# A change to a kernel

A Trainium2 kernel in Tile for eight cores. Each change is traced through the code before it is run; then its result is given, and at the end why.

## The inputs

From the reference program:

~~~python
kernel_name = 'mk_early_fusion_d1_tok_img768_r4_2d7279'
~~~

The reference program's inputs, by name, type and shape, before any split over the cores:

~~~text
x: bfloat16 [32, 3, 224, 224]
txt: bfloat16 [32, 77, 192]
L0_tok_W: bfloat16 [192, 768]
L0_tok_b: bfloat16 [192]
L0_ffn_fc1_w: bfloat16 [768, 192]
L0_ffn_fc1_b: bfloat16 [768]
L0_ffn_fc2_w: bfloat16 [192, 768]
L0_ffn_fc2_b: bfloat16 [192]
L0_ffn_gate_pair: bfloat16 [6, 2, 192]
L0_ffn_atom_in_w: bfloat16 [5, 768, 192]
L0_ffn_atom_in_b: bfloat16 [5, 768]
L0_ffn_atom_out_w: bfloat16 [5, 192, 768]
L0_ffn_atom_out_b: bfloat16 [5, 192]
L0_ffn_balance_bias: bfloat16 [6, 2]
~~~

## The kernel

This version passes the check below. Parts that the changes do not touch are left out, as marked.

~~~python
from concourse import mybir, bass
from concourse.libnrt import PhysicalAddress, get_dma_mask_from_physical, logical_to_physical_core_id
BF = mybir.dt.bfloat16
F32 = mybir.dt.float32
ALU = mybir.AluOpType
AF = mybir.ActivationFunctionType
AX = mybir.AxisListType
EPS = 1e-5
RN = 192.0 ** -0.5
NEG = -30000.0
SC = 1.0 / (192.0 ** 0.5)
ORDER = """
tok00:P0 tok01:P0 hs00:A0 tok10:P0 hs01:A0 st00:G2 st01:V0 pw00:G0 tok11:P0 hs10:A0 t2st:V0 pw01:G0 n00:V0 t2pw:G0
gh0:S0 n01:V0 gh1:S0 st10:G2 T00:P0 hs11:A0 gh3:S0 Te00:V0 T01:P0 cg0:A0 gy0:S0 st11:V0 wfc10:P0 pw10:G0 gy1:S0 Te01:A1
wfc11:P0 gh2:S0 n10:V0 pw11:G0 S1:P0 wfc1e1:A0 t2n:V0 cg0p:G0 gy3:S0 T10:P0 wfc1e0:A0 n11:V0 S0:P0 gy2:S0 mx1:V0 Te10:A1
ldw:S0 T11:P0 t2T:P0 wfc21:P0 Te11:A1 cTe:G0 t2Te:V0 mx0:V0 E1:A0 S2:P0 wfc2e1:V1 E0:A0 PT1:P0 S3:P0 mx2:V0 PTe1:A0
PT0:P0 mx3:V0 E2:A0 P1:P0 wfc20:P0 pr1:V0 PTe0:A0 cS:P0 E3:A0 PT2:P0 P0:P0 PTe2:V1 s21:A0 hb1:G0 cmx:V0 P2:P0 pr0:V0
PT3:P0 wfc2e0:A0 t2S:P0 sm1:G2 pr2:V0 waout:P0 cE:A0 s20:A0 cPT:P0 pq1:G0 cPTe:V0 t2mx:V0 PTe3:A0 cP:P0 wain:P0 s22:A0
sm0:G2 n21:V0 waoute:A0 cpr:V0 Y1:P0 pq0:G0 cs2:A0 Ye1:V1 t2E:A0 csm:V0 sm2:G2 f111:P0 tbl:A0 n20:V0 t2PT:P0 f110:P0
cpw2:G0 waine:V1 Y0:P0 P3:P0 chb:G0 Ye0:A0 cn2:V0 f112:P0 pq2:G0 cd:V0 csq:A0 f100:P0 cyx:G0 ge11:A0 t2PTe:V1 cg1:G0
f102:P0 n22:V0 ge12:A0 f101:P0 ge10:A0 pr3:V0 Y2:P0 ge00:A0 f21:P0 Ye2:V1 s23:A0 hb0:G0 ctanh:A0 ge01:A0 cg2:V0 ge02:A0
hb2:G0 cG:P0 f120:P0 ob1:A1 cGe:V0 sm3:V0 f122:P0 bc:G0 hb3:G0 ge20:A0 f121:P0 ge22:A0 f20:P0 pq3:G0 ge21:A0 send1:G0
n23:V0 t2P:P0 ob0:A1 Y3:P0 t2pr:V0 f22:P0 send0:G0 Ye3:A0 t2hb:G0 f130:P0 ob2:A1 t2pq:G0 ex:P0 ge30:A0 send2:G0 t2n2:V0
f132:P0 exg:A0 ws:V0 t2Y:P0 ge32:A0 ex2:P0 t2Ye:V0 f131:P0 exp:V0 f1t:P0 ge31:A0 get:A0 f23:P0 sendp:G0 f2t:P0 ob3:V0
send3:G0 obt:V0 sendt:G0 fin:P0 fo:V0
"""
ROWS = ("core_a", "core_b", "hbm")
def input_shard_spec():
    return {
        "x": (ROWS, None, None, None),
        "txt": (ROWS, None, None),
        "L0_ffn_atom_in_w": (None, ROWS, None),
        "L0_ffn_atom_in_b": (None, ROWS),
        "L0_ffn_atom_out_w": (None, None, ROWS),
    }
def kernel(tc, ins, outs):
    nc = tc.nc
# ... lines 38 to 43 left out
    land2 = nc.dram_tensor("land_t", [8, 68, 192], BF)
    GROUPS = [list(range(8))]
    with (
        tc.sbuf_pool(name="sb", bufs=1) as sb,
        tc.sbuf_pool(name="wk", bufs=3) as wk,
        tc.psum_pool(name="ps", bufs=8) as pp,
    ):
        def psum(shape, dtype=F32):
            return pp.tile(shape, dtype, name="pst", tag="ps")
        V, A, G, T = nc.vector, nc.scalar, nc.gpsimd, nc.tensor
        lands = [sb.tile([128, 8, 2, 192], BF, name=f"land{b}") for b in range(4)]
        PE, ACT, DVE, POOL, SP = mybir.EngineType.PE, mybir.EngineType.Activation, mybir.EngineType.DVE, mybir.EngineType.Pool, mybir.EngineType.SP
        ones = sb.tile([128, 128], BF, name="ones")
        V.memset(ones[:], 1.0)
        ident = sb.tile([128, 128], BF, name="ident")
        V.memset(ident[:], 0.0)
        pl = sb.tile([128, 8, 2, 192], BF, name="pl")
        wsb = sb.tile([96, 2, 2048], BF, name="wsb")
        txtb = sb.tile([125, 2, 192], BF, name="txtb")
        xs = sb.tile([112, 2, 4096], BF, name="xs")
        h_t2 = sb.tile([128, 192], BF, name="h_t2")
        gt = sb.tile([24, 2, 192], BF, name="gt")
        bb = sb.tile([24, 2], BF, name="bb")
        ain_s = sb.tile([96, 992], BF, name="ain_s")
        aout_s = sb.tile([96, 992], BF, name="aout_s")
        ainT = sb.tile([97, 992], BF, name="ainT")
        aoutT = sb.tile([97, 5, 192], BF, name="aoutT")
        fc1s = sb.tile([128, 1184], BF, name="fc1s")
        fc2s = sb.tile([96, 2, 768], BF, name="fc2s")
        fc1T = sb.tile([97, 2, 768], BF, name="fc1T")
        fc2T = sb.tile([128, 6, 192], BF, name="fc2T")
        b2bc = sb.tile([128, 192], BF, name="b2bc")
# ... lines 76 to 78 left out
        def load_x(b, h0, h1, eng=nc.sync):
            q, h = b // 2, b % 2
            for c in range(3):
                eng.dma_start(
                    out=xs[64 * h + 16 * c:64 * h + 16 * c + 16, q, 224 * h0:224 * h1].rearrange("p (h w) -> p h w", w=224),
                    in_=x[b, c].rearrange("(h p) w -> p h w", p=16)[:, h0:h1, :])
        for h in range(2):
            nc.gpsimd.dma_start(out=txtb[64 * h + 60:64 * h + 61], in_=tokb[None, None, :].to_broadcast([1, 2, 192]))
        G.affine_select(out=ident[:], in_=ident[:], pattern=[[-1, 128]], compare_op=ALU.not_equal, fill=1.0, base=0, channel_multiplier=1)
        for h in range(2):
            nc.gpsimd.dma_start(out=txtb[64 * h:64 * h + 60], in_=txt[h:4:2, 0:60, :].rearrange("b t d -> t b d"))
        for h0, h1 in ((0, 10), (10, 14)):
            load_x(0, h0, h1, nc.sync)
            load_x(1, h0, h1, nc.scalar)
        load_x(2, 0, 10, nc.sync)
        load_x(3, 0, 10, nc.gpsimd)
        load_x(2, 10, 14, nc.sync)
        nc.sync.dma_start(out=h_t2[:], in_=txt[:, 45:77, :])
        nc.sync.dma_start(out=gt[:], in_=gate[None].to_broadcast([4, 6, 2, 192]))
        nc.sync.dma_start(out=bb[:], in_=balb[None].to_broadcast([4, 6, 2]))
        nc.sync.dma_start(out=fc1s[:, 0:1152], in_=fc1w.rearrange("(p i) d -> p (i d)", i=6))
        nc.sync.dma_start(out=fc2s[:], in_=fc2w.rearrange("(k p) h -> p k h", p=96))
        nc.sync.dma_start(out=fc1T[96:97, 1, :].rearrange("o (i p) -> o i p", i=6), in_=fc1b[None].rearrange("o (p i) -> o i p", i=6))
        nc.sync.dma_start(out=b2bc[:], in_=fc2b[None].to_broadcast([128, 192]))
        V.memset(pl[:, 0:7].bitcast(F32), 0.0)
        V.memset(wsb[:].rearrange("p k (a f) -> p k a f", a=2)[:, :, :, 768:1024].bitcast(F32), 0.0)
        for k in range(2):
            V.tensor_copy(wsb[:, k, 1024:1792], wsb[:, k, 0:768])
        e0 = sb.tile([128, 128], BF, name="e0")
        V.memset(e0[:], 0.0)
        for h in range(2):
            G.affine_select(out=e0[:], in_=e0[:], pattern=[[0, 128]], compare_op=ALU.not_equal, fill=1.0, base=-60 - 64 * h, channel_multiplier=1)
        zero = sb.tile([128, 128], BF, name="zero")
        V.memset(zero[:], 0.0)
        mR = sb.tile([128, 128], BF, name="mR")
        G.affine_select(out=mR[:], in_=zero[:], pattern=[[-1, 128]], compare_op=ALU.is_ge, fill=NEG, base=0, channel_multiplier=1)
        def sub_mask(name, P, blk, nb, lo=0):
            t = sb.tile([P, P], BF, name=name)
            G.affine_select(out=t[:].rearrange("p (b n) -> p b n", b=nb), in_=mR[0:P, 0:P].rearrange("p (b n) -> p b n", b=nb),
                            pattern=[[blk, nb], [0, blk]], compare_op=ALU.is_ge, fill=NEG, base=blk - 1, channel_multiplier=-1)
            if lo:
                G.memset(t[:].rearrange("p (b n) -> p b n", b=nb)[:, :, 0:lo], NEG)
            return t
        mRc = sub_mask("mRc", 24, 6, 4)
        e1 = sb.tile([128, 128], BF, name="e1")
# ... lines 124 to 128 left out
        gsend = sb.tile([128, 4, 24], BF, name="gsend")
        V.memset(gsend[:], 0.0)
        hid = sb.tile([97, 384], BF, name="hid")
        yv = [sb.tile([128, 2, 224], BF, name=f"yv{b}") for b in range(4)]
        yvt = sb.tile([128, 224], BF, name="yvt")
        yvc = sb.tile([24, 194], BF, name="yvc")
# ... lines 135 to 139 left out
        y2s = [sb.tile([128, 2, 224], BF, name=f"y2s{b}") for b in range(4)]
        y2st = sb.tile([128, 224], BF, name="y2st")
        for t in y2s:
            V.memset(t[:, :, 192:224], 0.0)
        V.memset(y2st[:, 192:224], 0.0)
        V.memset(ain_s[:, 960:992], 0.0)
        V.memset(aout_s[:, 960:992], 0.0)
        V.memset(fc1s[:, 1152:1184], 0.0)
        V.memset(ainT[0:96, 960:992], 0.0)
        y2T = [sb.tile([97, 2, 256], BF, name=f"y2T{b}") for b in range(4)]
        y2Tt = sb.tile([97, 2, 68], BF, name="y2Tt")
        perm = [[sb.tile([128, 128], BF, name=f"perm{j}{tt}") for tt in range(2)] for j in range(2)]
        sel = sb.tile([128, 68], BF, name="sel")
        load_x(3, 10, 14, nc.gpsimd)
        G.memset(pl[:, 7].bitcast(F32), 0.0)
        parts = sb.tile([128, 2, 192], BF, name="parts")
        ev = sb.tile([128, 4, 8, 24], BF, name="ev")
        WT = sb.tile([128, 16, 192], BF, name="WT")
        warm_in = sb.tile([128, 2], F32, name="warm_in")
        V.memset(warm_in[:], 0.0)
        nh = sb.tile([128, 2], F32, name="nh")
        V.memset(nh[:], -0.5)
        ph = sb.tile([128, 2], F32, name="ph")
        V.memset(ph[:], 0.5)
        def warm():
            w = psum([128, 512])
            for _ in range(8):
                T.matmul(w[:].rearrange("p (a b) -> p a b", a=4), lhsT=ones[:], rhs=ones[:, None, :].to_broadcast([128, 4, 128]), start=True, stop=True)
            V.memset(parts[:].bitcast(F32), 0.0)
            A.activation(warm_in[:, 1:2], warm_in[:, 0:1], AF.Exp)
        def w_tok():
            for g in range(4):
                pw_ps = psum([128, 4, 192], BF)
                for u in range(4):
                    pw = 4 * g + u
                    for k in range(2):
                        T.transpose(pw_ps[:, u, 96 * k:96 * k + 96], wsb[:, k, pw:pw + 2033:16], ident[0:96, 0:96])
                V.tensor_copy(WT[:, 4 * g:4 * g + 4, :], pw_ps[:])
        def hot(n):
            w = psum([128, 512])
            for _ in range(n):
                T.matmul(w[:].rearrange("p (a b) -> p a b", a=4), lhsT=ones[:], rhs=ones[:, None, :].to_broadcast([128, 4, 128]), start=True, stop=True)
        C, S, ST = {}, {}, {}
        ITEMS = [(it[:-3], it[-2], int(it[-1])) for it in ORDER.split()]
        OPT = {name: o for name, _, o in ITEMS}
        def stage(*names):
            def deco(fn):
                for nm_ in names:
                    ST[nm_[0]] = lambda e, a=nm_[1:]: fn(*a, e)
                return fn
            return deco
        def evict(e, dst, src):
            (A.copy if e == "A" else V.tensor_copy)(dst, src)
        def ln_tiles(key, n):
            S["ln", key] = tuple(sb.tile([128, n], F32, name=f"ln{key}_{u}") for u in range(4))
        junk = sb.tile([128, 192], BF, name="junk")
        def ln_sums(key, j, src, P, dst=None):
            su, q = S["ln", key][0:2]
            if dst is not None:
                A.activation(dst, src, AF.Copy, accum_out=su[:P, j:j + 1])
            A.activation(junk[:P], src, AF.Square, scale=RN, accum_out=q[:P, j:j + 1])
        def ln_mid(key, P, srcs, o):
            su, q, m, t = (a[:P] for a in S["ln", key])
            n = q.shape[1]
            if o == 0:
                st = sb.tile([128, n, 6], F32, name=f"st{key}")
                mv = sb.tile([128, n, 2], F32, name=f"mv{key}")
                for j in range(n):
                    V.bn_stats(st[:P, j], srcs[j])
                for j in range(n):
                    V.bn_aggr(mv[:P, j], st[:P, j])
                V.tensor_scalar(q[:, :, None], mv[:P, :, 1:2], EPS, None, ALU.add)
                S["mean", key] = [mv[:P, j, 0:1] for j in range(n)]
                return
            S["mean", key] = [m[:, j:j + 1] for j in range(n)]
            if o == 1:
                V.tensor_scalar(m, su, 1.0 / 192, None, ALU.mult)
                V.scalar_tensor_tensor(t, su, 1.0 / 192 ** 2, su, ALU.mult, ALU.mult)
                V.tensor_tensor(q, q, t, ALU.subtract)
                V.tensor_scalar(q, q, 0.0, EPS, ALU.max, ALU.add)
            else:
                G.tensor_scalar(m, su, 1.0 / 192, None, ALU.mult)
                G.tensor_tensor(t, m, m, ALU.mult)
                G.tensor_tensor(q, q, t, ALU.subtract)
                G.tensor_scalar(q, q, 0.0, EPS, ALU.max, ALU.add)
        def ln_pow(key, P):
            q = S["ln", key][1][:P]
            G.tensor_tensor(q, q, nh[:P, 0:q.shape[1]], ALU.pow)
        def normalize(dst, src, key, j, P):
            V.tensor_scalar(dst, src, S["mean", key][j], S["ln", key][1][:P, j:j + 1], ALU.subtract, ALU.mult)
        def rowmax_neg(src, dst):
            V.tensor_reduce(dst, src, AX.X, ALU.max, negate=True)
        @stage(("wfc10", 0), ("wfc11", 1))
        def _(k, e):
            p = psum([128, 6, 128], BF)
            for i in range(6):
                o = 192 * i + 96 * k
                T.transpose(p[:, i, :], fc1s[:, o:o + 128], ident[:])
            S["wfc1", k] = p
        @stage(("wfc1e0", 0), ("wfc1e1", 1))
        def _(k, e):
            evict(e, fc1T[0:96, k, :], S["wfc1", k][0:96].rearrange("p i c -> p (i c)"))
        @stage(("wfc20", 0), ("wfc21", 3))
        def _(i0, e):
            p = psum([128, 3, 192], BF)
            for i in range(3):
                for k in range(2):
                    T.transpose(p[:, i, 96 * k:96 * k + 96], fc2s[:, k, i0 + i:768:6], ident[0:96, 0:96])
            S["wfc2", i0] = p
        @stage(("wfc2e0", 0), ("wfc2e1", 3))
        def _(i0, e):
            evict(e, fc2T[:, i0:i0 + 3, :], S["wfc2", i0][:])
        @stage(("wain", ain_s), ("waout", aout_s))
        def _(src, e):
            p = psum([128, 10, 96], BF)
            for a in range(10):
                T.transpose(p[:, a, :], src[:, 96 * a:96 * a + 128], ident[0:96, 0:96])
            S["w", id(src)] = p
        @stage(("waine",))
        def _(e):
            evict(e, ainT[0:96, 0:960].rearrange("p (a d) -> p a d", a=10), S["w", id(ain_s)][0:96])
        @stage(("waoute",))
        def _(e):
            evict(e, aoutT[0:96].rearrange("p a (k d) -> p (a k) d", k=2), S["w", id(aout_s)][0:96])
        yx = sb.tile([24, 2, 98], BF, name="yxc")
        hcs = sb.tile([24, 192], F32, name="hc")
        h2c = sb.tile([24, 192], F32, name="h2c")
        h2cb = sb.tile([24, 192], BF, name="h2cb")
        yf = sb.tile([24, 192], F32, name="yfc")
        rg = sb.tile([24, 2], F32, name="rgc")
        ry = sb.tile([24, 1], F32, name="ryc")
        dt = sb.tile([24, 2], F32, name="dtc")
        dd = sb.tile([24, 6], F32, name="ddc")
        junkc = sb.tile([24, 192], F32, name="junkc")
        ln_tiles("c2", 1)
        @stage(*[(f"gh{b}", b) for b in range(4)])
        def _(b, e):
            nc.sync.dma_start(out=hcs[6 * b:6 * b + 6], in_=hs[b][0:6, 0, :])
        @stage(*[(f"gy{b}", b) for b in range(4)])
        def _(b, e):
            nc.sync.dma_start(out=yvc[6 * b:6 * b + 6, 0:193], in_=yv[b][0:6, 0, 0:193])
        @stage(("csm",))
        def _(e):
            ln_mid("c2", 24, [h2c[:]], OPT["csm"])
        @stage(("cpw2", "c2"))
        def _(key, e):
            ln_pow(key, 24)
        @stage(("cS",))
        def _(e):
            s = C["s"] = psum([24, 24])
            T.matmul(s[:], lhsT=ident[0:24, 0:24], rhs=mRc[:], start=True, stop=False)
            for k in range(2):
                T.matmul(s[:], lhsT=yTc[:, k, :], rhs=yTc[:, k, :], start=False, stop=(k == 1))
        yTc = sb.tile([96, 2, 24], BF, name="yTc")
        @stage(("cTe",))
        def _(e):
            for q in range(2):
                G.tensor_copy(yTc[:].rearrange("p k (q h n) -> p k q h n", q=2, h=2)[:, :, q], yT[q][:, :, :, 0:6])
        nmc = sb.tile([24, 1], F32, name="nmc")
        Pc = sb.tile([24, 24], BF, name="Pc")
        PTc = sb.tile([24, 24], BF, name="PTc")
        rsc = sb.tile([24, 1], F32, name="rsc")
        @stage(("cmx",))
        def _(e):
            rowmax_neg(C["s"][:], nmc[:])
            V.tensor_scalar(nmc[:], nmc[:], SC, None, ALU.mult)
        @stage(("cE",))
        def _(e):
            A.activation(Pc[:], C["s"][:], AF.Exp, bias=nmc[:], scale=SC)
        @stage(("cPT",))
        def _(e):
            C["pt"] = psum([24, 24], BF)
            T.transpose(C["pt"][:], Pc[:], ident[0:24, 0:24])
        @stage(("cPTe",))
        def _(e):
            V.tensor_copy(PTc[:], C["pt"][:])
        @stage(("cP",))
        def _(e):
            C["pv"] = psum([24, 193])
            T.matmul(C["pv"][:], lhsT=PTc[:], rhs=yvc[:, 0:193], start=True, stop=True)
        @stage(("cpr",))
        def _(e):
            pv = C["pv"]
            V.reciprocal(rsc[:], pv[:, 192:193])
            V.scalar_tensor_tensor(h2c[:], pv[:, 0:192], rsc[:], hcs[:], ALU.mult, ALU.add, accum_out=S["ln", "c2"][0][:24, 0:1])
        @stage(("cs2",))
        def _(e):
            if OPT["csm"]:
                ln_sums("c2", 0, h2c[:], 24)
        @stage(("chb",))
        def _(e):
            G.tensor_copy(h2cb[:], h2c[:])
        @stage(("cn2",))
        def _(e):
            normalize(yf[:], h2c[:], "c2", 0, 24)
        @stage(("cyx",))
        def _(e):
            G.tensor_copy(yx[:, :, 0:96], yf[:].rearrange("p (k f) -> p k f", k=2))
        @stage(("csq",))
        def _(e):
            A.activation(junk[:24], yf[:], AF.Square, accum_out=ry[:])
        @stage(("cg0",))
        def _(e):
            for r in range(2):
                A.activation(junk[:24], gt[:, r, :], AF.Square, accum_out=rg[:, r:r + 1])
        @stage(("cg0p",))
        def _(e):
            G.tensor_scalar(rg[:], rg[:], 1e-24, None, ALU.max)
            G.tensor_tensor(rg[:], rg[:], nh[0:24, 0:2], ALU.pow)
        @stage(("cd",))
        def _(e):
            for r in range(2):
                V.scalar_tensor_tensor(junkc[:], yf[:], 1.0, gt[:, r, :], ALU.mult, ALU.mult, accum_out=dt[:, r:r + 1])
        @stage(("cg1",))
        def _(e):
            G.tensor_scalar(ry[:], ry[:], 1e-24, None, ALU.max)
            G.tensor_tensor(ry[:], ry[:], nh[0:24, 0:1], ALU.pow)
            G.tensor_tensor(dt[:], dt[:], rg[:], ALU.mult)
            G.tensor_tensor(dt[:], dt[:], ry[:].to_broadcast([24, 2]), ALU.mult)
            G.tensor_tensor(dt[:], dt[:], bb[:], ALU.add)
            G.tensor_tensor(dd[:, 0:1], dt[:, 0:1], dt[:, 1:2], ALU.subtract)
        @stage(("ctanh",))
        def _(e):
            A.activation(dd[:, 2:3], dd[:, 0:1], AF.Tanh, scale=0.5)
        @stage(("cg2",))
        def _(e):
            V.scalar_tensor_tensor(dd[:, 1:2], dd[:, 2:3], -1.0, dd[:, 2:3], ALU.mult, ALU.max)
            V.tensor_scalar(dd[:, 3:4], dd[:, 1:2], 0.5, 0.5, ALU.mult, ALU.add)
            V.scalar_tensor_tensor(yx[:, 0, 96:97], dd[:, 0:1], 0.0, dd[:, 3:4], ALU.is_ge, ALU.mult)
            V.scalar_tensor_tensor(yx[:, 0, 97:98], dd[:, 0:1], 0.0, dd[:, 3:4], ALU.is_lt, ALU.mult)
        @stage(("cG",))
        def _(e):
            pt2 = C["G"] = psum([98, 4, 24], BF)
            for k in range(2):
                T.transpose(pt2[0:96, 2 + k, :], h2cb[:, 96 * k:96 * k + 96], ident[0:24, 0:24])
            for k in range(2):
                T.transpose(pt2[0:98, k, :], yx[:, k, :], ident[0:24, 0:24])
        @stage(("cGe",))
        def _(e):
            V.tensor_copy(gsend[0:98, 0:2, :], C["G"][0:98, 0:2, :])
            V.tensor_copy(gsend[0:96, 2:4, :], C["G"][0:96, 2:4, :])
        yT = [sb.tile([96, 2, 2, 256], BF, name=f"yTq{q}") for q in range(2)]
        yTt = sb.tile([96, 2, 128], BF, name="yTt")
        hs = [sb.tile([128, 2, 192], F32, name=f"hs{b}") for b in range(4)]
        h2 = [sb.tile([128, 2, 192], F32, name=f"h2_{b}") for b in range(4)]
        h2b = [sb.tile([128, 2, 192], BF, name=f"h2b_{b}") for b in range(4)]
        h2t = sb.tile([128, 192], F32, name="h2t")
        h2bt = sb.tile([128, 192], BF, name="h2bt")
        nms = [sb.tile([128, 2], F32, name=f"nm{b}") for b in range(5)]
        rss = [sb.tile([128, 2, 1], F32, name=f"rs{b}") for b in range(5)]
        Ps = [sb.tile([128, 384], BF, name=f"P{b}") for b in range(5)]
        PTs = [sb.tile([128, 3, 128], BF, name=f"PT{b}") for b in range(5)]
        QJ = [(q, j) for q in range(2) for j in range(2)]
# ... lines 393 to 399 left out
        def _(q, j, e):
            s0 = 2048 * j
            hp = [psum([128, 192]) for _ in range(2)]
            for pw in range(16):
                for h in range(2):
                    T.matmul(hp[h][:], lhsT=xs[64 * h:64 * h + 48, q, s0 + pw:s0 + 2048:16], rhs=WT[64 * h:64 * h + 48, pw, :],
                             start=(pw == 0), stop=False, tile_position=(64 * h, 0))
            for h in range(2):
                T.matmul(hp[h][:], lhsT=(e0, e1)[j][64 * h:64 * h + 61, :], rhs=txtb[64 * h:64 * h + 61, q, :], start=False, stop=True, tile_position=(64 * h, 0))
            S["hp", q, j] = hp
        @stage(*[(f"hs{q}{j}", q, j) for q, j in QJ])
        def _(q, j, e):
            for h in range(2):
                if OPT[f"st{q}{j}"]:
                    ln_sums(f"k{q}{j}", h, S["hp", q, j][h][:], 128, hs[2 * q + h][:, j, :])
                else:
                    A.copy(hs[2 * q + h][:, j, :], S["hp", q, j][h][:])
        @stage(*[(f"st{q}{j}", q, j) for q, j in QJ])
        def _(q, j, e):
            ln_mid(f"k{q}{j}", 128, [t[:] for t in S["hp", q, j]], OPT[f"st{q}{j}"])
        @stage(*[(f"pw{q}{j}", q, j) for q, j in QJ])
        def _(q, j, e):
            ln_pow(f"k{q}{j}", 128)
        @stage(*[(f"n{q}{j}", q, j) for q, j in QJ])
        def _(q, j, e):
            for h in range(2):
                normalize(yv[2 * q + h][:, j, 0:192], hs[2 * q + h][:, j, :], f"k{q}{j}", h, 128)
        @stage(*[(f"T{q}{j}", q, j) for q, j in QJ])
        def _(q, j, e):
            pt = S["T", q, j] = psum([128, 2, 2, 128], BF)
            for h in range(2):
                for k in range(2):
                    T.transpose(pt[:, k, h, :], yv[2 * q + h][:, j, 96 * k:96 * k + 128], ident[:])
        @stage(*[(f"Te{q}{j}", q, j) for q, j in QJ])
        def _(q, j, e):
            evict(e, yT[q][:, :, :, 128 * j:128 * j + 128], S["T", q, j][0:96])
        @stage(*[(f"S{b}", b) for b in range(4)])
        def _(b, e):
            y = yT[b // 2][:, :, b % 2, :]
            s = S["s", b] = psum([128, 384])
            T.matmul(s[:, 0:128], lhsT=ident[:], rhs=mR[:], start=True, stop=False)
            for k in range(2):
                T.matmul(s[:, 0:128], lhsT=y[:, k, 0:128], rhs=y[:, k, 0:128], start=False, stop=(k == 1))
            T.matmul(s[:, 128:384], lhsT=y[:, 0, 128:256], rhs=y[:, 0, :], start=True, stop=False)
            T.matmul(s[:, 256:384], lhsT=ident[:], rhs=mR[:], start=False, stop=False)
            T.matmul(s[:, 128:384], lhsT=y[:, 1, 128:256], rhs=y[:, 1, :], start=False, stop=True)
        @stage(*[(f"mx{b}", b) for b in range(4)])
        def _(b, e):
            s, nm = S["s", b], nms[b]
            rowmax_neg(s[:, 0:128], nm[:, 0:1])
            rowmax_neg(s[:, 128:384], nm[:, 1:2])
            V.tensor_scalar(nm[:], nm[:], SC, None, ALU.mult)
        @stage(*[(f"E{b}", b) for b in range(4)])
        def _(b, e):
            s, nm, P = S["s", b], nms[b], Ps[b]
            A.activation(P[:, 0:128], s[:, 0:128], AF.Exp, bias=nm[:, 0:1], scale=SC)
            A.activation(P[:, 128:384], s[:, 128:384], AF.Exp, bias=nm[:, 1:2], scale=SC)
        @stage(*[(f"PT{b}", b) for b in range(4)], ("t2PT", 4))
        def _(b, e):
            pt = S["pt", b] = psum([128, 3, 128], BF)
            for i in range(3):
                T.transpose(pt[:, i, :], Ps[b][:, 128 * i:128 * i + 128], ident[:])
        @stage(*[(f"PTe{b}", b) for b in range(4)], ("t2PTe", 4))
        def _(b, e):
            evict(e, PTs[b][:], S["pt", b][:])
        @stage(*[(f"P{b}", b) for b in range(4)])
        def _(b, e):
            pv = S["pv", b] = psum([128, 2, 193])
            T.matmul(pv[:, 0, :], lhsT=PTs[b][:, 0, :], rhs=yv[b][:, 0, 0:193], start=True, stop=True)
            for i in range(2):
                T.matmul(pv[:, 1, :], lhsT=PTs[b][:, 1 + i, :], rhs=yv[b][:, i, 0:193], start=(i == 0), stop=(i == 1))
        @stage(*[(f"pr{b}", b) for b in range(4)])
        def _(b, e):
            pv = S["pv", b]
            V.reciprocal(rss[b][:], pv[:, :, 192:193])
            for j in range(2):
                V.scalar_tensor_tensor(h2[b][:, j, :], pv[:, j, 0:192], rss[b][:, j], hs[b][:, j, :], ALU.mult, ALU.add, accum_out=S["ln", f"b{b}"][0][:, j:j + 1])
        @stage(*[(f"s2{b}", b) for b in range(4)])
        def _(b, e):
            if OPT[f"sm{b}"]:
                for j in range(2):
                    ln_sums(f"b{b}", j, h2[b][:, j, :], 128)
        @stage(*[(f"sm{b}", b) for b in range(4)])
        def _(b, e):
            ln_mid(f"b{b}", 128, [h2[b][:, j, :] for j in range(2)], OPT[f"sm{b}"])
        @stage(*[(f"pq{b}", b) for b in range(4)])
        def _(b, e):
            ln_pow(f"b{b}", 128)
        @stage(*[(f"hb{b}", b) for b in range(4)])
        def _(b, e):
            G.tensor_tensor(h2b[b][:], h2[b][:], b2bc[:, None, :].to_broadcast([128, 2, 192]), ALU.add)
        @stage(*[(f"n2{b}", b) for b in range(4)])
        def _(b, e):
            for j in range(2):
                normalize(y2s[b][:, j, 0:192], h2[b][:, j, :], f"b{b}", j, 128)
        @stage(*[(f"Y{b}", b) for b in range(4)])
        def _(b, e):
            pt = S["Y", b] = psum([128, 2, 256], BF)
            for j in range(2):
                for k in range(2):
                    T.transpose(pt[:, k, 128 * j:128 * j + 128], y2s[b][:, j, 96 * k:96 * k + 128], ident[:])
        @stage(*[(f"Ye{b}", b) for b in range(4)])
        def _(b, e):
            evict(e, y2T[b][0:96], S["Y", b][0:96])
        @stage(("t2st",))
        def _(e):
            st = sb.tile([128, 6], F32, name="stt2")
            S["mvt"] = sb.tile([128, 2], F32, name="mvt2")
            V.bn_stats(st[:], h_t2[:])
            V.bn_aggr(S["mvt"][:], st[:])
            V.tensor_scalar(S["ln", "t"][1][:], S["mvt"][:, 1:2], EPS, None, ALU.add)
        @stage(("t2pw",))
        def _(e):
            q = S["ln", "t"][1]
            G.tensor_tensor(q[:], q[:], nh[:, 0:1], ALU.pow)
        @stage(("t2n",))
        def _(e):
            V.tensor_scalar(yvt[:, 0:192], h_t2[:], S["mvt"][:, 0:1], S["ln", "t"][1][:], ALU.subtract, ALU.mult)
        @stage(("t2T",))
        def _(e):
            pt = S["T", "t"] = psum([128, 2, 128], BF)
            for k in range(2):
                T.transpose(pt[:, k, :], yvt[:, 96 * k:96 * k + 128], ident[:])
        @stage(("t2Te",))
        def _(e):
            V.tensor_copy(yTt[:], S["T", "t"][0:96])
        @stage(("t2S",))
        def _(e):
            s = S["s", 4] = psum([128, 384])
            for k in range(2):
                T.matmul(s[:, 256:384], lhsT=yTt[:, k, :], rhs=yTt[:, k, :], start=(k == 0), stop=False)
            T.matmul(s[:, 256:384], lhsT=ident[:], rhs=mR2[:], start=False, stop=True)
            for k in range(2):
                for b in range(4):
                    T.matmul(s[32 * b:32 * b + 32, 0:256], lhsT=yTt[:, k, 32 * b:32 * b + 32], rhs=yT[b // 2][:, k, b % 2, :],
                             start=(k == 0), stop=(k == 1), tile_position=(0, 32 * b))
        @stage(("t2mx",))
        def _(e):
            nm = nms[4]
            rowmax_neg(S["s", 4][:], nm[:, 0:1])
            V.tensor_scalar(nm[:, 0:1], nm[:, 0:1], SC, None, ALU.mult)
        @stage(("t2E",))
        def _(e):
            A.activation(Ps[4][:], S["s", 4][:], AF.Exp, bias=nms[4][:, 0:1], scale=SC)
        @stage(("t2P",))
        def _(e):
            pv = S["pv", 4] = psum([128, 193])
            T.matmul(pv[:], lhsT=PTs[4][:, 2, :], rhs=yvt[:, 0:193], start=True, stop=False)
            for tt in range(2):
                for b in range(4):
                    T.matmul(pv[32 * b:32 * b + 32, :], lhsT=PTs[4][:, tt, 32 * b:32 * b + 32], rhs=yv[b][:, tt, 0:193],
                             start=False, stop=(tt == 1), tile_position=(0, 32 * b))
        @stage(("t2pr",))
        def _(e):
            pv = S["pv", 4]
            st = sb.tile([128, 6], F32, name="stt3")
            S["mvt3"] = sb.tile([128, 2], F32, name="mvt3")
            V.reciprocal(rss[4][:, 0], pv[:, 192:193])
            V.scalar_tensor_tensor(h2t[:], pv[:, 0:192], rss[4][:, 0], h_t2[:], ALU.mult, ALU.add)
            V.bn_stats(st[:], h2t[:])
            V.bn_aggr(S["mvt3"][:], st[:])
            V.tensor_scalar(S["ln", "t2"][1][:], S["mvt3"][:, 1:2], EPS, None, ALU.add)
        @stage(("t2pq",))
        def _(e):
            q = S["ln", "t2"][1]
            G.tensor_tensor(q[:], q[:], nh[:, 0:1], ALU.pow)
        @stage(("t2hb",))
        def _(e):
            G.tensor_tensor(h2bt[:], h2t[:], b2bc[:], ALU.add)
        @stage(("t2n2",))
        def _(e):
            V.tensor_scalar(y2st[:, 0:192], h2t[:], S["mvt3"][:, 0:1], S["ln", "t2"][1][:], ALU.subtract, ALU.mult)
        @stage(("t2Y",))
        def _(e):
            pt = S["Y", "t"] = psum([128, 2, 128], BF)
            for k in range(2):
                T.transpose(pt[:, k, :], y2st[:, 96 * k:96 * k + 128], ident[:])
        @stage(("t2Ye",))
        def _(e):
            for k in range(2):
                evict(e, y2Tt[0:96, k, :].rearrange("p (b n) -> p b n", b=4), S["Y", "t"][0:96, k, :].rearrange("p (b n) -> p b n", b=4)[:, :, 15:32])
        ob = [sb.tile([128, 2, 192], BF, name=f"ob{b}") for b in range(4)]
        ob2 = sb.tile([68, 192], BF, name="obt")
        gm = [sb.tile([128, 6, 256], BF, name=f"gm{b}") for b in range(4)]
        gmt = sb.tile([128, 6, 68], BF, name="gmt")
        def ffn1(key, N, yy, i0, per):
            f = S["f", key] = psum([128, per, N])
            for i in range(per):
                for k in range(2):
                    K = 96 + k
                    T.matmul(f[:, i, :], lhsT=fc1T[0:K, k, 128 * (i0 + i):128 * (i0 + i) + 128], rhs=yy[0:K, k, :], start=(k == 0), stop=(k == 1))
        BI = [(b, i) for b in range(4) for i in range(3)]
        @stage(*[(f"f1{b}{i}", b, i) for b, i in BI])
        def _(b, i, e):
            ffn1((b, i), 256, y2T[b], 2 * i, 2)
        @stage(*[(f"ge{b}{i}", b, i) for b, i in BI])
        def _(b, i, e):
            A.activation(gm[b][:, 2 * i:2 * i + 2, :], S["f", (b, i)][:], AF.Gelu)
        @stage(("f1t",))
        def _(e):
            ffn1("t", 68, y2Tt, 0, 6)
        @stage(("get",))
        def _(e):
            A.activation(gmt[:], S["f", "t"][:], AF.Gelu)
        @stage(("tbl",))
        def _(e):
            A.activation(warm_in[:, 1:2], warm_in[:, 0:1], AF.Gelu)
        @stage(*[(f"f2{b}", b) for b in range(4)])
        def _(b, e):
            o = S["o", b] = psum([128, 2, 192])
            for j in range(2):
                for tt in range(2):
                    T.matmul(o[:, j, :], lhsT=perm[j][tt][:], rhs=h2b[b][:, tt, :], start=(tt == 0), stop=False)
                for i in range(6):
                    T.matmul(o[:, j, :], lhsT=gm[b][:, i, j:j + 255:2], rhs=fc2T[:, i, :], start=False, stop=(i == 5))
        @stage(*[(f"ob{b}", b) for b in range(4)])
        def _(b, e):
            evict(e, ob[b][:], S["o", b][:])
        @stage(("f2t",))
        def _(e):
            o = S["o", "t"] = psum([68, 192])
            T.matmul(o[:], lhsT=sel[:], rhs=h2bt[:], start=True, stop=False)
            for i in range(6):
                T.matmul(o[:], lhsT=gmt[:, i, :], rhs=fc2T[:, i, :], start=False, stop=(i == 5))
        @stage(("obt",))
        def _(e):
            V.tensor_copy(ob2[:], S["o", "t"][:])
        evt = ev[:].rearrange("p k r (b n) -> p k (r b) n", n=6)
        ws = sb.tile([128, 2, 2], F32, name="ws")
        @stage(("ex",))
        def _(e):
            tw = C["tw"] = psum([128, 2, 2])
            for n in range(6):
                p0 = 32 * (n % 4)
                T.matmul(tw[p0:p0 + 32, n // 4, :], lhsT=evt[:, 0, :, n], rhs=ident[:, 96:98], start=True, stop=True, tile_position=(0, p0))
            hp = C["hx"] = psum([128, 384])
            sets = [(0, slice(0, 2), 0), (1, slice(2, 4), 64), (2, slice(4, 6), 128), (3, slice(0, 5, 2), 192), (4, slice(1, 6, 2), 288)]
            for a, sl, o in sets:
                n = 64 if a < 3 else 96
                for k in range(2):
                    K = 96 + k
                    T.matmul(hp[:, o:o + n], lhsT=ainT[0:K, 192 * a + 96 * k:192 * a + 96 * k + 128], rhs=evt[0:K, k, :, sl].rearrange("p i n -> p n i"), start=(k == 0), stop=(k == 1))
        @stage(("ws",))
        def _(e):
            V.tensor_copy(ws[:, 0, :], C["tw"][:, 0, :])
            V.tensor_copy(ws[0:64, 1, :], C["tw"][0:64, 1, :])
        @stage(("exg",))
        def _(e):
            A.activation(hid[0:96], C["hx"][0:96], AF.Gelu)
        @stage(("ex2",))
        def _(e):
            pA = psum([128, 2, 192])
            pB = psum([64, 2, 192])
            for n in range(6):
                left = n // 2
                right = 3 + n % 2
                lcol = left * 64 + (n % 2) * 32
                rcol = 192 + (n % 2) * 96 + (n // 2) * 32
                tgt = pA if n < 4 else pB
                p0 = 32 * (n % 4)
                for r, (col, dst) in enumerate(((lcol, right), (rcol, left))):
                    T.matmul(tgt[p0:p0 + 32, r, :], lhsT=hid[0:97, col:col + 32], rhs=aoutT[0:97, dst, :], start=True, stop=True, tile_position=(0, p0))
            C["pAB"] = ((pA, 128), (pB, 64))
        @stage(("exp",))
        def _(e):
            tmp = [sb.tile([128, 192], F32, name=f"ext{t}") for t in range(2)]
            for t, (pt, P) in enumerate(C["pAB"]):
                V.tensor_scalar(tmp[t][0:P], pt[0:P, 0, :], ws[0:P, t, 0:1], None, ALU.mult)
            for t, (pt, P) in enumerate(C["pAB"]):
                V.scalar_tensor_tensor(parts[0:P, t, :], pt[0:P, 1, :], ws[0:P, t, 1:2], tmp[t][0:P], ALU.mult, ALU.add)
        @stage(("fin",))
        def _(e):
            f = C["fin"] = psum([128, 2, 192])
            ff = f[:].rearrange("p a b -> p (a b)")
            T.matmul(ff, lhsT=ident[:], rhs=parts[:].rearrange("p a b -> p (a b)"), start=True, stop=False)
            for n in range(6):
                p0 = 32 * (n % 4)
                for k in range(2):
                    T.matmul(f[p0:p0 + 32, n // 4, 96 * k:96 * k + 96], lhsT=evt[0:96, 2 + k, :, n], rhs=ident[0:96, 0:96], start=False, stop=False, tile_position=(0, p0))
            for r in range(1, 8):
                T.matmul(ff, lhsT=ident[:], rhs=pl[:, r].rearrange("p a b -> p (a b)"), start=False, stop=(r == 7))
        @stage(("fo",))
        def _(e):
            f = C["fin"]
            fo = sb.tile([128, 2, 192], BF, name="fo")
            V.tensor_copy(fo[:, 0, :], f[:, 0, :])
            V.tensor_copy(fo[0:64, 1, :], f[0:64, 1, :])
            nc.scalar.dma_start(out=out[:, 0:4, :].rearrange("i n d -> n i d"), in_=fo[:, 0, :])
            nc.scalar.dma_start(out=out[:, 4:6, :].rearrange("i n d -> n i d"), in_=fo[0:64, 1, :])
        def consts2():
            for j in range(2):
                for tt in range(2):
                    V.memset(perm[j][tt][:, 64 - 64 * tt:128 - 64 * tt], 0.0)
                    V.tensor_copy(perm[j][tt][:, 64 * tt:64 * tt + 64], ident[:, j:j + 127:2])
            V.tensor_copy(sel[:].rearrange("p (b n) -> p b n", b=4), ident[:].rearrange("p (b n) -> p b n", b=4)[:, :, 15:32])
            V.memset(hid[96:97], 0.125)
            for t in y2T + [y2Tt]:
                V.memset(t[96:97, 1, :], 1.0)
            V.memset(yx[:, 1, 96:97], 1.0)
            V.memset(yx[:, 1, 97:98], 0.0)
            V.memset(ainT[96:97, :], 0.0)
        @stage(("ldw",))
        def _(e):
            nc.sync.dma_start(out=ain_s[:, 0:960].rearrange("p (a d) -> p a d", a=5), in_=ainw.rearrange("a h d -> h a d"))
            nc.sync.dma_start(out=aout_s[:, 0:960].rearrange("p (a d) -> p a d", a=10), in_=aoutw.rearrange("a (k p) h -> p (a k) h", p=96))
            nc.sync.dma_start(out=ainT[96:97, 0:960].rearrange("p (a k d) -> p a k d", a=5, k=2)[:, :, 1, :], in_=ainb[None])
            nc.sync.dma_start(out=aoutT[96:97], in_=aoutb[None])
        with tc.collective(replica_groups=GROUPS, shared_outs=[ev[:], pl[:]] + [l[:] for l in lands] + [land2[:]], sems=8) as cc:
            def to_rank0(sem, pairs, acq, stores, own=()):
                for arm in tc.SwitchCoreId([POOL, SP], n=128):
                    me = arm.logical % 8
                    base = arm.logical - me
                    def ph_(r):
                        return logical_to_physical_core_id(base + r, arm.node_id_4, trn_type="TRN2")
                    tgt = ph_(0)
                    if me:
                        pa = PhysicalAddress.from_phys(tgt, node_id=arm.node_id_4)
                        mask = get_dma_mask_from_physical(arm.pa.phys, tgt)
                        for dst, src in pairs(me):
                            cc.remote_dma(dst, src, remote_sem=sem, pid=pa.pnc, routing_id=pa.rid, dma_engine_mask=mask, local_sem=cc.sems[7])
                    else:
                        for o, i in own:
                            nc.sync.dma_start(out=o, in_=i)
                        cc.wait_entry_barrier(synchronizes=acq)
                        tot = sum(bin(get_dma_mask_from_physical(ph_(r), tgt)).count("1") for r in range(1, 8))
                        cc.wait_inc(sem, tot * len(pairs(1)), acquire=acq)
                        for o, i in stores:
                            nc.sync.dma_start(out=o, in_=i)
            def bcast():
                inc = cc.remote_dma_broadcast_einops(ev[:], gsend[:], remote_sem=cc.sems[0], repeat="R p k f -> S p k R f")
                cc.wait_inc(cc.sems[0], inc, acquire=[ev[:]])
            def send_parts():
                to_rank0(cc.sems[1], lambda me: [(pl[:, me], parts[:])], [pl[:]], [])
            def send(b):
                if b == "t":
                    to_rank0(cc.sems[6], lambda me: [(land2[me], ob2[:])], [land2[:]],
                             [(out[4:32, 256:273, :].rearrange("b t d -> b (t d)"),
                               land2[1:8].rearrange("r (b t) d -> (r b) (t d)", b=4))],
                             [(out[0:4, 256:273, :], ob2[:])])
                    return
                to_rank0(cc.sems[2 + b],
                         lambda me: [(lands[b][:, me].rearrange("p a d -> p (a d)"), ob[b][:].rearrange("p a d -> p (a d)"))],
                         [lands[b][:]],
                         [(out[4 + b:32:4, 6:256, :].rearrange("r (p a) d -> p r (a d)", a=2), lands[b][3:128, 1:8].rearrange("p r a d -> p r (a d)"))],
                         [(out[b, 6:256, :].rearrange("(p a) d -> p (a d)", a=2), ob[b][3:128].rearrange("p a d -> p (a d)"))])
            def settle():
                srcs = [parts[:], ob2[:]] + [o[:] for o in ob]
                for arm in tc.SwitchCoreId([POOL, SP], n=128):
                    me = arm.logical % 8
                    if me:
                        tgt = logical_to_physical_core_id(arm.logical - me, arm.node_id_4, trn_type="TRN2")
                        n = bin(get_dma_mask_from_physical(arm.pa.phys, tgt)).count("1")
                        cc.wait_inc(cc.sems[7], n * len(srcs), acquire_for_writing=srcs, block_collective=True)
            ST["bc"] = lambda e: bcast()
            ST["sendp"] = lambda e: send_parts()
            for b in (0, 1, 2, 3, "t"):
                ST[f"send{b}"] = lambda e, b=b: send(b)
# ... lines 757 to 764 left out
~~~

## The check

Each version is built for the chip and then run in the instruction-level simulator with its race detector on. The run must end, and the outputs must be finite and agree with the reference within bounds. A version can fail by a data race, a semaphore race, a deadlock, NaN or inf, wrong values, a read of memory that it has not written, or a refusal by the build. The simulator fills memory that was never written with NaN and refuses most reads of bytes that still belong to an earlier tile. Tile gives a tile its slot at its first write; tiles of one tag take their slots in the order in which the code first writes them, while other ready work may be reordered; a deadlock over slots is found when the kernel is built.

## Change 1, to the kernel above

~~~diff
--- before.py
+++ after.py
@@ -10,19 +10,19 @@
 NEG = -30000.0
 SC = 1.0 / (192.0 ** 0.5)
 ORDER = """
-tok00:P0 tok01:P0 hs00:A0 tok10:P0 hs01:A0 st00:G2 st01:V0 pw00:G0 tok11:P0 hs10:A0 t2st:V0 pw01:G0 n00:V0 t2pw:G0
-gh0:S0 n01:V0 gh1:S0 st10:G2 T00:P0 hs11:A0 gh3:S0 Te00:V0 T01:P0 cg0:A0 gy0:S0 st11:V0 wfc10:P0 pw10:G0 gy1:S0 Te01:A1
-wfc11:P0 gh2:S0 n10:V0 pw11:G0 S1:P0 wfc1e1:A0 t2n:V0 cg0p:G0 gy3:S0 T10:P0 wfc1e0:A0 n11:V0 S0:P0 gy2:S0 mx1:V0 Te10:A1
-ldw:S0 T11:P0 t2T:P0 wfc21:P0 Te11:A1 cTe:G0 t2Te:V0 mx0:V0 E1:A0 S2:P0 wfc2e1:V1 E0:A0 PT1:P0 S3:P0 mx2:V0 PTe1:A0
-PT0:P0 mx3:V0 E2:A0 P1:P0 wfc20:P0 pr1:V0 PTe0:A0 cS:P0 E3:A0 PT2:P0 P0:P0 PTe2:V1 s21:A0 hb1:G0 cmx:V0 P2:P0 pr0:V0
-PT3:P0 wfc2e0:A0 t2S:P0 sm1:G2 pr2:V0 waout:P0 cE:A0 s20:A0 cPT:P0 pq1:G0 cPTe:V0 t2mx:V0 PTe3:A0 cP:P0 wain:P0 s22:A0
-sm0:G2 n21:V0 waoute:A0 cpr:V0 Y1:P0 pq0:G0 cs2:A0 Ye1:V1 t2E:A0 csm:V0 sm2:G2 f111:P0 tbl:A0 n20:V0 t2PT:P0 f110:P0
-cpw2:G0 waine:V1 Y0:P0 P3:P0 chb:G0 Ye0:A0 cn2:V0 f112:P0 pq2:G0 cd:V0 csq:A0 f100:P0 cyx:G0 ge11:A0 t2PTe:V1 cg1:G0
-f102:P0 n22:V0 ge12:A0 f101:P0 ge10:A0 pr3:V0 Y2:P0 ge00:A0 f21:P0 Ye2:V1 s23:A0 hb0:G0 ctanh:A0 ge01:A0 cg2:V0 ge02:A0
-hb2:G0 cG:P0 f120:P0 ob1:A1 cGe:V0 sm3:V0 f122:P0 bc:G0 hb3:G0 ge20:A0 f121:P0 ge22:A0 f20:P0 pq3:G0 ge21:A0 send1:G0
-n23:V0 t2P:P0 ob0:A1 Y3:P0 t2pr:V0 f22:P0 send0:G0 Ye3:A0 t2hb:G0 f130:P0 ob2:A1 t2pq:G0 ex:P0 ge30:A0 send2:G0 t2n2:V0
-f132:P0 exg:A0 ws:V0 t2Y:P0 ge32:A0 ex2:P0 t2Ye:V0 f131:P0 exp:V0 f1t:P0 ge31:A0 get:A0 f23:P0 sendp:G0 f2t:P0 ob3:V0
-send3:G0 obt:V0 sendt:G0 fin:P0 fo:V0
+tok00:P0 tok01:P0 hs00:A0 tok10:P0 hs01:A0 st00:V1 st01:V0 pw00:G0 tok11:P0 hs10:A0 t2st:V0 pw01:G0 n00:V0 t2pw:G0
+gh1:S0 cg0:A0 n01:V0 gh3:S0 st10:G2 T00:P0 gh0:S0 t2n:V0 hs11:A0 T01:P0 Te00:V0 gy0:S0 wfc11:P0 Te01:A1 pw10:G0 st11:V0
+gy1:S0 wfc10:P0 gh2:S0 S1:P0 wfc1e0:A0 n10:V0 pw11:G0 wfc20:P0 mx1:V0 wfc1e1:A0 gy3:S0 S0:P0 cg0p:G0 gy2:S0 n11:V0
+t2T:P0 T10:P0 E1:A0 ldw:S0 wfc21:P0 mx0:V0 Te10:A1 PT1:P0 T11:P0 wfc2e0:A0 PTe1:V1 cTe:G0 Te11:V0 P1:P0 E0:A0 t2Te:V0
+S2:P0 pr1:V0 wfc2e1:A0 PT0:P0 S3:P0 PTe0:A0 mx2:V0 hb1:G0 s21:A0 P0:P0 mx3:V0 cS:P0 E2:A0 t2S:P0 sm1:G2 cmx:V0 E3:A0
+pr0:V0 PT2:P0 PTe2:A0 pq1:G0 PT3:P0 t2mx:V0 waout:P0 cE:A0 s20:A0 hb0:G0 cPT:P0 P2:P0 n21:V0 t2E:A0 cPTe:V0 sm0:G2
+pr2:V0 Y1:P0 PTe3:A0 cP:P0 t2PT:P0 waoute:A0 P3:P0 Ye1:V1 wain:P0 pq0:G0 pr3:V0 s22:A0 f112:P0 hb2:G0 f111:P0 n20:V0
+s23:A0 tbl:A0 sm2:G2 cpr:V0 Y0:P0 f110:P0 cs2:A0 t2PTe:V1 Ye0:A0 csm:V0 t2P:P0 pq2:G0 ge11:A0 waine:V1 f100:P0 ge10:A0
+cpw2:G0 f101:P0 n22:V0 ge12:A0 hb3:G0 f102:P0 cn2:V0 cd:V0 Y2:P0 csq:A0 chb:G0 f21:P0 ge02:A0 t2pr:V0 cg1:G0 Ye2:A0
+ge00:A0 f120:P0 sm3:V0 ob1:A1 f121:P0 t2pq:G0 ctanh:A0 ge01:A0 f122:P0 cg2:V0 cyx:G0 ge20:A0 pq3:G0 t2n2:V0 cG:P0 f20:P0
+ge21:A0 cGe:V0 n23:V0 bc:G0 ge22:A0 send1:G0 t2hb:G0 Y3:P0 ob0:A1 f22:P0 Ye3:A0 send0:G0 t2Y:P0 f130:P0 ob2:A1 t2Ye:V0
+f131:P0 send2:G0 ge30:A0 f132:P0 ge31:A0 f1t:P0 ge32:A0 get:A0 ex:P0 f2t:P0 ws:V0 exg:A0 ex2:P0 obt:V0 f2B:P0 sendt:G0
+exa:A0 exp:V0 f23:P0 obB:V0 sendp:G0 fin0:P0 ob3:V0 send3:G0 fin:P0 fo:V0
 """
 ROWS = ("core_a", "core_b", "hbm")
 def input_shard_spec():
@@ -57,7 +57,7 @@
         V.memset(ones[:], 1.0)
         ident = sb.tile([128, 128], BF, name="ident")
         V.memset(ident[:], 0.0)
-        pl = sb.tile([128, 8, 2, 192], BF, name="pl")
+        pl = sb.tile([96, 8, 2, 192], BF, name="pl")
         wsb = sb.tile([96, 2, 2048], BF, name="wsb")
         txtb = sb.tile([125, 2, 192], BF, name="txtb")
         xs = sb.tile([112, 2, 4096], BF, name="xs")
@@ -152,7 +152,7 @@
         sel = sb.tile([128, 68], BF, name="sel")
         load_x(3, 10, 14, nc.gpsimd)
         G.memset(pl[:, 7].bitcast(F32), 0.0)
-        parts = sb.tile([128, 2, 192], BF, name="parts")
+        parts = sb.tile([96, 2, 192], BF, name="parts")
         ev = sb.tile([128, 4, 8, 24], BF, name="ev")
         WT = sb.tile([128, 16, 192], BF, name="WT")
         warm_in = sb.tile([128, 2], F32, name="warm_in")
@@ -165,7 +165,6 @@
             w = psum([128, 512])
             for _ in range(8):
                 T.matmul(w[:].rearrange("p (a b) -> p a b", a=4), lhsT=ones[:], rhs=ones[:, None, :].to_broadcast([128, 4, 128]), start=True, stop=True)
-            V.memset(parts[:].bitcast(F32), 0.0)
             A.activation(warm_in[:, 1:2], warm_in[:, 0:1], AF.Exp)
         def w_tok():
             for g in range(4):
@@ -604,17 +603,17 @@
         @stage(("tbl",))
         def _(e):
             A.activation(warm_in[:, 1:2], warm_in[:, 0:1], AF.Gelu)
-        @stage(*[(f"f2{b}", b) for b in range(4)])
-        def _(b, e):
-            o = S["o", b] = psum([128, 2, 192])
-            for j in range(2):
+        @stage(*[(f"f2{b}", b, (0, 1)) for b in range(3)], ("f23", 3, (0,)), ("f2B", 3, (1,)))
+        def _(b, js, e):
+            o = S["o", b, js[-1]] = psum([128, 2, 192])
+            for j in js:
                 for tt in range(2):
                     T.matmul(o[:, j, :], lhsT=perm[j][tt][:], rhs=h2b[b][:, tt, :], start=(tt == 0), stop=False)
                 for i in range(6):
                     T.matmul(o[:, j, :], lhsT=gm[b][:, i, j:j + 255:2], rhs=fc2T[:, i, :], start=False, stop=(i == 5))
-        @stage(*[(f"ob{b}", b) for b in range(4)])
-        def _(b, e):
-            evict(e, ob[b][:], S["o", b][:])
+        @stage(*[(f"ob{b}", b, 0, 2) for b in range(3)], ("ob3", 3, 0, 1), ("obB", 3, 1, 2))
+        def _(b, a, z, e):
+            evict(e, ob[b][:, a:z, :], S["o", b, z - 1][:, a:z, :])
         @stage(("f2t",))
         def _(e):
             o = S["o", "t"] = psum([68, 192])
@@ -625,13 +624,13 @@
         def _(e):
             V.tensor_copy(ob2[:], S["o", "t"][:])
         evt = ev[:].rearrange("p k r (b n) -> p k (r b) n", n=6)
-        ws = sb.tile([128, 2, 2], F32, name="ws")
+        ws = sb.tile([96, 2, 2], F32, name="ws")
         @stage(("ex",))
         def _(e):
             tw = C["tw"] = psum([128, 2, 2])
             for n in range(6):
-                p0 = 32 * (n % 4)
-                T.matmul(tw[p0:p0 + 32, n // 4, :], lhsT=evt[:, 0, :, n], rhs=ident[:, 96:98], start=True, stop=True, tile_position=(0, p0))
+                p0 = 32 * (n // 2)
+                T.matmul(tw[p0:p0 + 32, n % 2, :], lhsT=evt[:, 0, :, n], rhs=ident[:, 96:98], start=True, stop=True, tile_position=(0, p0))
             hp = C["hx"] = psum([128, 384])
             sets = [(0, slice(0, 2), 0), (1, slice(2, 4), 64), (2, slice(4, 6), 128), (3, slice(0, 5, 2), 192), (4, slice(1, 6, 2), 288)]
             for a, sl, o in sets:
@@ -641,51 +640,49 @@
                     T.matmul(hp[:, o:o + n], lhsT=ainT[0:K, 192 * a + 96 * k:192 * a + 96 * k + 128], rhs=evt[0:K, k, :, sl].rearrange("p i n -> p n i"), start=(k == 0), stop=(k == 1))
         @stage(("ws",))
         def _(e):
-            V.tensor_copy(ws[:, 0, :], C["tw"][:, 0, :])
-            V.tensor_copy(ws[0:64, 1, :], C["tw"][0:64, 1, :])
+            V.tensor_copy(ws[:], C["tw"][0:96])
         @stage(("exg",))
         def _(e):
             A.activation(hid[0:96], C["hx"][0:96], AF.Gelu)
         @stage(("ex2",))
         def _(e):
-            pA = psum([128, 2, 192])
-            pB = psum([64, 2, 192])
+            C["px"] = [psum([96, 2, 192]) for _ in range(2)]
             for n in range(6):
                 left = n // 2
                 right = 3 + n % 2
                 lcol = left * 64 + (n % 2) * 32
                 rcol = 192 + (n % 2) * 96 + (n // 2) * 32
-                tgt = pA if n < 4 else pB
-                p0 = 32 * (n % 4)
+                tgt = C["px"][n % 2]
+                p0 = 32 * (n // 2)
                 for r, (col, dst) in enumerate(((lcol, right), (rcol, left))):
                     T.matmul(tgt[p0:p0 + 32, r, :], lhsT=hid[0:97, col:col + 32], rhs=aoutT[0:97, dst, :], start=True, stop=True, tile_position=(0, p0))
-            C["pAB"] = ((pA, 128), (pB, 64))
+        ext = [sb.tile([96, 192], F32, name=f"ext{t}") for t in range(2)]
+        @stage(("exa",))
+        def _(e):
+            A.activation(ext[1][:], C["px"][1][:, 0, :], AF.Copy, scale=ws[:, 1, 0:1])
         @stage(("exp",))
         def _(e):
-            tmp = [sb.tile([128, 192], F32, name=f"ext{t}") for t in range(2)]
-            for t, (pt, P) in enumerate(C["pAB"]):
-                V.tensor_scalar(tmp[t][0:P], pt[0:P, 0, :], ws[0:P, t, 0:1], None, ALU.mult)
-            for t, (pt, P) in enumerate(C["pAB"]):
-                V.scalar_tensor_tensor(parts[0:P, t, :], pt[0:P, 1, :], ws[0:P, t, 1:2], tmp[t][0:P], ALU.mult, ALU.add)
+            V.tensor_scalar(ext[0][:], C["px"][0][:, 0, :], ws[:, 0, 0:1], None, ALU.mult)
+            for t in range(2):
+                V.scalar_tensor_tensor(parts[:, t, :], C["px"][t][:, 1, :], ws[:, t, 1:2], ext[t][:], ALU.mult, ALU.add)
+        @stage(("fin0",))
+        def _(e):
+            f = C["fin"] = psum([96, 2, 192])
+            T.matmul(f[:].rearrange("p a b -> p (a b)"), lhsT=ident[0:96, 0:96], rhs=parts[:].rearrange("p a b -> p (a b)"), start=True, stop=False)
+            for n in range(6):
+                p0 = 32 * (n // 2)
+                for k in range(2):
+                    T.matmul(f[p0:p0 + 32, n % 2, 96 * k:96 * k + 96], lhsT=evt[0:96, 2 + k, :, n], rhs=ident[0:96, 0:96], start=False, stop=False, tile_position=(0, p0))
         @stage(("fin",))
         def _(e):
-            f = C["fin"] = psum([128, 2, 192])
-            ff = f[:].rearrange("p a b -> p (a b)")
-            T.matmul(ff, lhsT=ident[:], rhs=parts[:].rearrange("p a b -> p (a b)"), start=True, stop=False)
-            for n in range(6):
-                p0 = 32 * (n % 4)
-                for k in range(2):
-                    T.matmul(f[p0:p0 + 32, n // 4, 96 * k:96 * k + 96], lhsT=evt[0:96, 2 + k, :, n], rhs=ident[0:96, 0:96], start=False, stop=False, tile_position=(0, p0))
+            ff = C["fin"][:].rearrange("p a b -> p (a b)")
             for r in range(1, 8):
-                T.matmul(ff, lhsT=ident[:], rhs=pl[:, r].rearrange("p a b -> p (a b)"), start=False, stop=(r == 7))
+                T.matmul(ff, lhsT=ident[0:96, 0:96], rhs=pl[:, r].rearrange("p a b -> p (a b)"), start=False, stop=(r == 7))
         @stage(("fo",))
         def _(e):
-            f = C["fin"]
-            fo = sb.tile([128, 2, 192], BF, name="fo")
-            V.tensor_copy(fo[:, 0, :], f[:, 0, :])
-            V.tensor_copy(fo[0:64, 1, :], f[0:64, 1, :])
-            nc.scalar.dma_start(out=out[:, 0:4, :].rearrange("i n d -> n i d"), in_=fo[:, 0, :])
-            nc.scalar.dma_start(out=out[:, 4:6, :].rearrange("i n d -> n i d"), in_=fo[0:64, 1, :])
+            fo = sb.tile([96, 2, 192], BF, name="fo")
+            V.tensor_copy(fo[:], C["fin"][:])
+            nc.scalar.dma_start(out=out[:, 0:6, :].rearrange("i (n a) d -> n i (a d)", a=2), in_=fo[:].rearrange("p a d -> p (a d)"))
         def consts2():
             for j in range(2):
                 for tt in range(2):
~~~

### Trace

**Step 1: the hunks, in order.**
- ORDER is rewritten. `st00` goes from G2 to V1, several evictions change engine, and `f2B`, `obB`, `exa` and `fin0` are new. The sends now run 1, 0, 2, t, p, 3.
- `pl` goes from 128 to 96 partitions.
- `parts` goes from 128 to 96 partitions.
- `warm` loses the memset of `parts`.
- The `f2`/`ob` stages: b=3 is split by j into two PSUM tiles, keyed `S["o", b, js[-1]]`.
- `ws` becomes [96, 2, 2]. In `ex`, `tw` uses p0 = 32*(n//2) and column n%2.
- The `ws` copy becomes a single copy of `tw[0:96]`.
- `ex2` fills two [96, 2, 192] tiles `C["px"]`.
- `exa` is an ACT copy with scale, `ext` is hoisted, and `exp` is rewritten.
- `fin` is split into `fin0` and `fin`. `fo` is 96 rows with one store.

**Step 2: does every ORDER item follow the items that feed it?** The build-time dictionaries need their writer to be traced first.
- Head: `hs00` precedes `st00`, `pw00`, `n00`. `st01`, `pw01` precede `n01`. `hs10` precedes `gh3`, `gh2` and `st10`; `t2st`, `t2pw` precede `t2n`. `n10` precedes `gy3`, `gy2`, `T10`. `n11` precedes `T11`.
- Middle: `Te10` precedes `cTe`, which reads only columns 0:6 of yT[1], and `Te11` precedes `S2`. `ldw` precedes `waout` and `wain`. `s21`, `sm1`, `pq1`, `n21`, `Y1`, `Ye1`, `f112` come in that order, and `t2mx`, `t2E`, `t2PT`, `t2PTe`, `t2P`, `t2pr` likewise.
- Tail: `ge10`, `ge12`, `ge11` precede `f21`. `cn2`, `cd`, `csq`, `cg1`, `ctanh`, `cg2`, `cyx`, `cG`, `cGe`, `bc` are ordered. `t2hb` and `get` precede `f2t`. `ge32` precedes `f2B` and `f23`.
- No reader is ahead of its writer.

**Step 3: does V1 for `st00` give the same statistics?** `OPT["st00"]` is 1, so `hs00` takes `ln_sums`, which fills su with the sum and q with the sum of (x·192^-0.5)², that is E[x²]. The o==1 branch computes m = su/192 and t = su·(1/192²)·su = mean², then q-t, then max 0 and plus EPS. `pw00` applies the power -0.5. `sm3:V0` takes bn_stats, and `s23` then does nothing. These match the other branches.

**Step 4: can eight PSUM slots run out?** Counting live tiles along ORDER:
- `tok00` and `tok01` hold 4. `hs00` frees 2, `tok10` brings 4 again, and `st01` frees two. `tok11` brings 4.
- Near `T11`, live are S0, wfc20, t2T, wfc21, PT1 and T11: 6. `wfc2e0`, `PTe1` and `Te11` bring that to 3.
- At `f110`, live are t2PT, wain, f112, f111, Y0 and f110: 6, since `cpr` has freed cP.
- At `f21`, live are t2P, f100, f101, f102, Y2 and f21: 6.
- At the end `ex` holds 2 and `f2t` makes 3. `ws` and `exg` leave 1, `ex2` makes 3, and `obt` leaves 2. `f2B` makes 3, `exp` leaves 1, `f23` makes 2, and `fin0` is at 2 after `obB`.

The peak is 6 of 8. Every reader sits before any allocation that would need its slot, so no cycle over slots forms.

**Step 5: the split of `f2`.** For b=0..2, js=(0,1) gives key 1; `ob` has a=0, z=2, so it reads key 1, slice 0:2. `f23` writes o[:,0,:] under key 0, and `ob3` reads key 0, slice 0:1. `f2B` writes o[:,1,:] under key 1, and `obB` reads slice 1:2. No unwritten half is read. `send3` follows both `obB` and `ob3`, and reads `ob[3][:]`.

**Step 6: the node layout.** For n=0: p0=0, a=0. For n=3: p0=32, a=1. For n=5: p0=64, a=1. The six values cover all three quadrants times both columns, so `tw[0:96]` is written in full before the `ws` copy. In `ex2`, n=3 has left=1, right=4, lcol=96, rcol=320; these are the old formulas, and the target px[1][32:64] matches ws[32:64,1]. Each px tile gets three quadrants and r=0,1. Size is 2·192·4 = 1536 bytes, inside one bank.

**Step 7: was the removed memset needed?** `parts` used to have rows 64:128 of t=1 that `exp` never wrote. Now `parts[:, t, :]` for t=0,1 covers 96×2×192. `fin0` and `send_parts` read exactly those bytes. `pl` slots 1..7 are zeroed by memsets that follow the new shape.

**Step 8: `exa`.** It reads PSUM on ScalarE and writes fp32 SBUF; scale is a [96,1] fp32 operand. The Trainium skill's ScalarE page allows a per-partition pointer scale. `ws` precedes it. Could it collide with VectorE in px[1]'s bank? The VectorE read of px[1] also reads `ext[1]`, which `exa` produces, so it is ordered after. The first VectorE instruction in `exp` reads px[0], another bank. Each VectorE instruction has one PSUM tensor input.

**Step 9: accumulation in `fin0`/`fin`.** The first matmul has start=True, M=96 and 384 columns, so by the Trainium skill's PSUM page it clears quadrants 0..2 and sets all bits that later matmuls use. The quadrant matmuls add with start=False at p0 0, 32, 64. `f2B`, `f23` and `fin0` each hold their own bank, so no second start falls in fin's bank. `fin` ends with r=7.

**Step 10: the store.** `fo[32n'+i, (a d)]` goes to out[i, 2n'+a, d]. With n = 2n'+a, the layout of Step 6 matches. Both sides hold 96·384 elements.

**Step 11: sends.** Nonzero ranks only issue DMAs and do not wait for rank 0 beyond `bc`, which is ahead of every send. Rank 0 waiting in `sendt` blocks nothing that remote `obt` needs. `t2hb` after `send1` on Pool waits only for remote `ob1`, which needs no later rank 0 work. Each send keeps its own semaphore. `sendp` counts mask bits per pair, not partitions; that the library posts the same count for 96 rows rests on unprinted code, though 68-row `ob2` uses the same formula. `settle` still has six sources for six sends. Part of to_rank0's surroundings and the driver loop are left out; no verdict is taken from them.

**Step 12: weighing.** No fault was met. The riskiest new access is the read of `parts` without a memset. It is closed by `V.scalar_tensor_tensor(parts[:, t, :], ...)` over both t and all 96 rows. Second is the scaled Copy, closed by the pointer operand rule. The forecast is that this version passes.

Verdict before the run: it passes the check (chance of passing: 85 in 100).

### Result

The version passed the check.

## Why change 1 passed

A near version read memory that it had not written, or went out of bounds:

~~~text
concourse.bass_interp.WorkerFailure: Worker process crashed during simulation: 2 (exit code 1), 3 (exit code 1), 4 (exit code 1), 5 (exit code 1), 6 (exit code 1), 7 (exit code 1), 8 (exit code 1)
Worker 2 raised RuntimeError: Attempt to read data for sbuf tensor pl_111 (id: 12) accessed memory that's uninitialized
(The other workers' errors are in this exception's `raised`, and on stderr.)
~~~

From that version to this one (the hunks that bear on the fault; one other is left out):

~~~diff
--- before.py
+++ after.py
@@ -101,4 +101,5 @@
         nc.sync.dma_start(out=fc1T[96:97, 1, :].rearrange("o (i p) -> o i p", i=6), in_=fc1b[None].rearrange("o (p i) -> o i p", i=6))
         nc.sync.dma_start(out=b2bc[:], in_=fc2b[None].to_broadcast([128, 192]))
+        V.memset(pl[:, 0:7].bitcast(F32), 0.0)
         V.memset(wsb[:].rearrange("p k (a f) -> p k a f", a=2)[:, :, :, 768:1024].bitcast(F32), 0.0)
         for k in range(2):
@@ -151,4 +152,5 @@
         sel = sb.tile([128, 68], BF, name="sel")
         load_x(3, 10, 14, nc.gpsimd)
+        G.memset(pl[:, 7].bitcast(F32), 0.0)
         parts = sb.tile([96, 2, 192], BF, name="parts")
         ev = sb.tile([128, 4, 8, 24], BF, name="ev")
~~~

The easiest place to break is `fin`, which the change rewrites. On every core it runs `for r in range(1, 8)` over `pl[:, r]`, now with 96 rows. Only rank 0 receives those slots: in `to_rank0` the cores with nonzero `me` send `(pl[:, me], parts[:])` to rank 0's `pl`, and only the `else` arm announces the count with `acquire=[pl[:]]`. On the other seven cores nothing arrives in `pl`.

Their only printed writers are `V.memset(pl[:, 0:7].bitcast(F32), 0.0)` and `G.memset(pl[:, 7].bitcast(F32), 0.0)`. Together they cover slots 0 to 6 and 7. Both slice the tile, so they follow its change from 128 to 96 partitions. They stand unchanged in this version.

The near version lacks both lines. Its message names `pl_111` as uninitialized in worker 2 and lists workers 2 to 8 as crashed. Worker 1, likely rank 0, is absent, which fits: its slots 1 to 7 are filled by the seven senders. The deciding rule, that a version can fail by a read of never-written memory, comes from the check and the message.

The removed `parts` memset is a different case, because `exp` now writes all 96 rows of both `t` before `fin0` and `sendp` read them.

On a chip. No chip run of this version is shown, and a pass in the simulator leaves that open.

The trace in hindsight. The forecast was right. Step 7 decided it, with "`pl` slots 1..7 are zeroed by memsets that follow the new shape", though it does not say that the seven nonzero ranks depend on those memsets alone. Step 11 is false in "`t2hb` after `send1` on Pool waits only for remote `ob1`": `cc.wait_inc` by default executes nothing and holds no engine, and `t2hb` touches no buffer in `acquire=[lands[b][:]]`, so that count does not hold it. The PSUM counts of step 4 recount to a peak of 6. Step 11's doubt about the count posted for 96 rows, which rested on unprinted library code, is settled for the simulator by the pass.

To carry over. When a landing buffer is filled remotely on one rank only but read by code that every rank runs, check that local writes cover each slot read on the other ranks, especially when the buffer is reshaped or nearby memsets are removed.
